# A change to a kernel

A Trainium2 kernel in raw Bass. Each change is traced through the code before it is run; then its result is given, and at the end why.

## The reference

~~~python
import numpy as np
import jax
import jax.numpy as jnp
def _softmax(x, axis=-1):
    return jax.nn.softmax(x, axis=axis)
def _gelu(x):
    return jax.nn.gelu(x, approximate=True)
def _silu(x):
    return jax.nn.silu(x)
def _sigmoid(x):
    return jax.nn.sigmoid(x)
def _layernorm(x, axis=-1, eps=1e-05):
    m = jnp.mean(x, axis=axis, keepdims=True)
    v = jnp.var(x, axis=axis, keepdims=True)
    return (x - m) / jnp.sqrt(v + eps)
def _scatter_add(tgt, idx, src, axis=0):
    return tgt.at[idx].add(src)
def _segment_sum(src, seg, n):
    return jax.ops.segment_sum(src, seg, n)
kernel_name = 'mk_rec_standalone_d1_rec_r8_12985b'
def setup_inputs(seed: int=0):
    np.random.seed(seed)
    _w = jnp.asarray
    def _rec_inputs():
        import jax
        import jax.numpy as jnp
        _rk = jax.random.key(seed)
        r_ids = jax.random.randint(jax.random.fold_in(_rk, 1), (512, 32, 20), 0, 12500, jnp.int32)
        r_lengths = jax.random.randint(jax.random.fold_in(_rk, 2), (512, 32), 0, 21, jnp.int32)
        return (r_ids, r_lengths)
    r_ids, r_lengths = _rec_inputs()
    def _L0_rec_setup():
        import jax, jax.numpy as jnp
        import numpy as np
        B, F, V, L, E = (512, 32, 12500, 20, 64)
        key = jax.random.key(seed)
        k1, k2, k3 = jax.random.split(key, 3)
        ids = jax.random.randint(k1, (B, F, L), 0, V, dtype=jnp.int64)
        lengths = jax.random.randint(k2, (B, F), 0, L + 1, dtype=jnp.int64)
        tables = jax.random.normal(k3, (F, V, E), dtype=jnp.float32) * 0.02
        return {'ids': ids, 'lengths': lengths, 'tables': tables}
    _L0_rec_all = _L0_rec_setup()
    _L0_rec_in = {k: v for k, v in _L0_rec_all.items() if k in ('tables',)}
    del _L0_rec_all
    return {'r_ids': r_ids, 'r_lengths': r_lengths, 'L0_rec_tables': _L0_rec_in['tables']}
def reference(r_ids, r_lengths, L0_rec_tables):
    import jax
    import jax.numpy as jnp
    def _L0_rec_ref(ids, lengths, tables):
        import jax, jax.numpy as jnp
        import numpy as np
        B, F, V, L, E = (512, 32, 12500, 20, 64)
        F_, V_, E_ = tables.shape
        Bq, _, L_ = ids.shape
        flat = tables.reshape(F_ * V_, E_)
        offs = jnp.arange(F_, dtype=ids.dtype)[None, :, None] * V_
        emb = flat[ids + offs]
        mask = (jnp.arange(L_) < lengths[..., None]).astype(emb.dtype)
        pooled = jnp.einsum('bfle,bfl->bfe', emb, mask)
        out = pooled.reshape(Bq, F_ * E_)
        return jnp.nan_to_num(out)
    y = _L0_rec_ref(r_ids, r_lengths, L0_rec_tables)
    return y
_drawn_inputs = setup_inputs
def setup_inputs(seed=0):
    import zlib
    import numpy as np
    out = dict(_drawn_inputs(seed))
    spreads = {}
    factors = {}
    for name, (base, spread) in spreads.items():
        noise = np.random.default_rng([zlib.crc32(name.encode()), seed]).standard_normal(out[name].shape)
        drawn = base * np.exp(spread * noise) if base else spread * noise
        out[name] = jnp.asarray(drawn.astype(out[name].dtype))
    for name, factor in factors.items():
        out[name] = (out[name] * factor).astype(out[name].dtype)
    return out
~~~

## The kernel

This version passes the check below.

~~~python
from contextlib import ExitStack
import concourse.bass as bass
from concourse import mybir
P = 128
SLOTS = 4
SKIP = 1 << 22
FMAX = 3.4028234663852886e38
ALU = mybir.AluOpType
F32 = mybir.dt.float32
I32 = mybir.dt.int32
AX_X = mybir.AxisListType.X
def build_embedding_bag(nc, ids, lengths, tables, out):
    B, F, L = ids.shape
    _, V, E = tables.shape
    BLOCKS = B // P
    TILES = BLOCKS * F
    STEPS = TILES // SLOTS
    assert B % P == 0 and F % SLOTS == 0 and F * V + SKIP < 1 << 24
    table_rows = tables.rearrange("f v e -> (f v) e")
    ids_rows = ids.rearrange("(k p) f l -> p k (f l)", p=P)
    length_rows = lengths.rearrange("(k p) f -> p k f", p=P)
    out_rows = out.rearrange("(k p) n -> k p n", p=P)
    with ExitStack() as ctx:
        def sb(name, shape, dt):
            return ctx.enter_context(nc.sbuf_tensor(name, shape, dt))
        def sem(name):
            return ctx.enter_context(nc.semaphore(name))
        id_tile = sb("id_tile", [P, BLOCKS, F * L], I32)
        len_tile = sb("len_tile", [P, BLOCKS, F], I32)
        first_row = sb("first_row", [P, F, L], I32)
        position = sb("position", [P, F, L], I32)
        masked = sb("masked", [P, F, L], I32)
        row_of = sb("row_of", [P, TILES, L], I32)
        row_now = sb("row_now", [P, SLOTS, L], I32)
        rows = sb("rows", [P, SLOTS, L * E], F32)
        pooled = sb("pooled", [P, BLOCKS, F * E], F32)
        clamped = sb("clamped", [P, F * E], F32)
        is_number = sb("is_number", [P, F * E], I32)
        result = sb("result", [P, BLOCKS, F * E], F32)
        ids_in = sem("ids_in")
        lengths_in = sem("lengths_in")
        iotas_done = sem("iotas_done")
        index_step = sem("index_step")
        buffer_ready = [sem(f"buffer_ready{s}") for s in range(SLOTS)]
        rows_in = [sem(f"rows_in{s}") for s in range(SLOTS)]
        fill_begun = sem("fill_begun")
        pooled_done = sem("pooled_done")
        clean_step = sem("clean_step")
        block_done = sem("block_done")
        stored = sem("stored")
        block = ctx.enter_context(nc.Block())
        @block.sync
        def _(sp):
            sp.dma_start(id_tile[:], ids_rows).then_inc(ids_in, 16)
            sp.dma_start(len_tile[:], length_rows).then_inc(lengths_in, 16)
            for k in range(BLOCKS):
                sp.wait_ge(block_done, k + 1)
                sp.dma_start(out_rows[k], result[:, k, :]).then_inc(stored, 16)
            sp.wait_ge(stored, 16 * BLOCKS)
        @block.gpsimd
        def _(pool):
            nc.gpsimd.iota(first_row[:], pattern=[[V, F], [0, L]], base=0, channel_multiplier=0).then_inc(iotas_done, 1)
            nc.gpsimd.iota(position[:], pattern=[[0, F], [1, L]], base=0, channel_multiplier=0).then_inc(iotas_done, 1)
            last_row = pool.to_reg(F * V - 1)
            with pool.Fori(0, STEPS) as step:
                for s in range(SLOTS):
                    pool.wait_ge(buffer_ready[s], step + 1)
                    pool.sem_inc(fill_begun, 1)
                    for l in range(L):
                        nc.gpsimd.indirect_dma_start(
                            out=rows[:, s, l * E:(l + 1) * E], out_offset=None, in_=table_rows,
                            in_offset=bass.IndirectOffsetOnAxis(ap=row_now[:, s, l:l + 1], axis=0),
                            bounds_check=last_row, oob_is_err=False).then_inc(rows_in[s], 16)
        @block.vector
        def _(dve):
            dve.wait_ge(iotas_done, 2)
            dve.wait_ge(ids_in, 16)
            dve.wait_ge(lengths_in, 16)
            n = 0
            for k in range(BLOCKS):
                idx = row_of[:, k * F:(k + 1) * F, :]
                lens = len_tile[:, k, :].unsqueeze(2).to_broadcast([P, F, L])
                nc.vector.tensor_tensor(masked[:], position[:], lens, ALU.is_ge).then_inc(index_step, 1)
                nc.vector.tensor_tensor(idx, id_tile[:, k, :].rearrange("p (f l) -> p f l", l=L), first_row[:],
                                        ALU.add).then_inc(index_step, 1)
                n += 2
                dve.wait_ge(index_step, n)
                nc.vector.scalar_tensor_tensor(out=idx, in0=masked[:], scalar=float(SKIP), in1=idx,
                                               op0=ALU.mult, op1=ALU.add).then_inc(index_step, 1)
                n += 1
                dve.wait_ge(index_step, n)
            for s in range(SLOTS):
                nc.vector.memset(rows[:, s, :], 0.0).then_inc(index_step, 1)
                n += 1
                dve.wait_ge(index_step, n)
                nc.vector.tensor_copy(row_now[:, s, :], row_of[:, s, :]).then_inc(buffer_ready[s], 1)
            def pool_tile(step, s):
                t = step * SLOTS + s
                dve.wait_ge(rows_in[s], (step + 1) * 16 * L)
                nc.vector.tensor_reduce(
                    out=pooled[:].rearrange("p k (f e) -> p (k f) e", e=E)[:, bass.ds(t, 1), :].rearrange("p a e -> p (a e)"),
                    in_=rows[:, s, :].rearrange("p (l e) -> p e l", e=E), axis=AX_X, op=ALU.add).then_inc(pooled_done, 1)
                dve.wait_ge(pooled_done, t + 1)
            with dve.Fori(0, STEPS - 1) as step:
                for s in range(SLOTS):
                    pool_tile(step, s)
                    nc.vector.memset(rows[:, s, :], 0.0).then_inc(index_step, 1)
                    dve.wait_ge(index_step, step * SLOTS + (n + s + 1))
                    nc.vector.tensor_copy(row_now[:, s, :],
                                          row_of[:, bass.ds((step + 1) * SLOTS + s, 1), :].rearrange("p a l -> p (a l)")
                                          ).then_inc(buffer_ready[s], 1)
            for s in range(SLOTS):
                pool_tile(STEPS - 1, s)
            c = 0
            for k in range(BLOCKS):
                nc.vector.memset(result[:, k, :], 0.0).then_inc(clean_step, 1)
                nc.vector.tensor_scalar(clamped[:], pooled[:, k, :], FMAX, -FMAX, ALU.min, ALU.max).then_inc(clean_step, 1)
                nc.vector.tensor_tensor(is_number[:], pooled[:, k, :], pooled[:, k, :], ALU.is_equal).then_inc(clean_step, 1)
                c += 3
                dve.wait_ge(clean_step, c)
                nc.vector.copy_predicated(result[:, k, :], is_number[:], clamped[:]).then_inc(block_done, 1)
                dve.wait_ge(block_done, k + 1)
_INS = ["r_ids", "r_lengths", "L0_rec_tables"]
def kernel(**inputs):
    import numpy as _np
    import concourse.bacc as _bacc
    from concourse import mybir as _mybir
    from concourse.bass_utils import run_bass_kernel_spmd as _run
    nc = _bacc.Bacc("TRN2", target_bir_lowering=False, num_devices=1)
    arrays, args = {}, []
    for name in _INS:
        a = _np.ascontiguousarray(inputs[name])
        arrays[f"in_{name}_dram"] = a
        args.append(nc.dram_tensor(f"in_{name}_dram", a.shape, _mybir.dt.from_np(a.dtype), kind="ExternalInput").ap())
    B, F, _ = inputs["r_ids"].shape
    E = inputs["L0_rec_tables"].shape[2]
    out = nc.dram_tensor("out_0_dram", (B, F * E), _mybir.dt.float32, kind="ExternalOutput").ap()
    build_embedding_bag(nc, *args, out)
    r = _run(nc, [arrays], core_ids=[0])
    return r.results[0]["out_0_dram"]
~~~

## The check

Each version is built for the chip and then run in the instruction-level simulator with its race detector on. The run must end, and the outputs must be finite and agree with the reference within bounds. A version can fail by a data race, a semaphore race, a deadlock, NaN or inf, wrong values, a read of memory that it has not written, or a refusal by the build. The simulator fills memory that was never written with NaN and refuses most reads of bytes that still belong to an earlier tile.

## Change 1, to the kernel above

~~~diff
--- before.py
+++ after.py
@@ -2,139 +2,448 @@
 import concourse.bass as bass
 from concourse import mybir
 P = 128
-SLOTS = 4
+M = 20
+ROUNDS = 4
+TRIO = 3
+GROUP = 2 * TRIO
+SETS = 3
+CHUNKS = 7
+PER_CHUNK = 6
+SLOTS = 3
+CLEAN = 256
+LAG = 2
 SKIP = 1 << 22
 FMAX = 3.4028234663852886e38
+MAGIC = 12582912.0
 ALU = mybir.AluOpType
+ACT = mybir.ActivationFunctionType
 F32 = mybir.dt.float32
+F16 = mybir.dt.float16
+BF16 = mybir.dt.bfloat16
 I32 = mybir.dt.int32
 AX_X = mybir.AxisListType.X
-def build_embedding_bag(nc, ids, lengths, tables, out):
+def geometry(B, V):
+    J = -(-V // P)
+    HALF = B // 2
+    return J, HALF, 1 + CHUNKS * PER_CHUNK
+def build_embedding_bag(nc, ids, lengths, tables, lookup_ids, lookup_lengths, lookup_place, ramps, fold, out):
     B, F, L = ids.shape
     _, V, E = tables.shape
+    J, HALF, GROUPS = geometry(B, V)
+    G = F - M
     BLOCKS = B // P
-    TILES = BLOCKS * F
-    STEPS = TILES // SLOTS
-    assert B % P == 0 and F % SLOTS == 0 and F * V + SKIP < 1 << 24
+    FPR = M // ROUNDS
+    PHASES = 2 * FPR
+    WIDE = J * TRIO
+    JC = J // CHUNKS
+    CE = JC * E
+    PADDED = GROUPS * GROUP
+    PIECES = G * E // CLEAN
+    assert BLOCKS == ROUNDS and M % ROUNDS == 0 and J % CHUNKS == 0 and JC % 2 == 0 and G % SLOTS == 0
+    assert PADDED >= HALF and TRIO * L <= 64 and WIDE <= 512 and HALF <= 256 and 2 * E == P
+    assert (M - 1) * V + J * P <= F * V and F * V + SKIP < 1 << 24
     table_rows = tables.rearrange("f v e -> (f v) e")
-    ids_rows = ids.rearrange("(k p) f l -> p k (f l)", p=P)
-    length_rows = lengths.rearrange("(k p) f -> p k f", p=P)
     out_rows = out.rearrange("(k p) n -> k p n", p=P)
+    half_rows = out.rearrange("(h k p) n -> h p k n", h=2, p=P)
     with ExitStack() as ctx:
         def sb(name, shape, dt):
             return ctx.enter_context(nc.sbuf_tensor(name, shape, dt))
+        def psum(name, shape, dt):
+            return ctx.enter_context(nc.psum_tensor(name, shape, dt))
         def sem(name):
             return ctx.enter_context(nc.semaphore(name))
-        id_tile = sb("id_tile", [P, BLOCKS, F * L], I32)
-        len_tile = sb("len_tile", [P, BLOCKS, F], I32)
-        first_row = sb("first_row", [P, F, L], I32)
-        position = sb("position", [P, F, L], I32)
-        masked = sb("masked", [P, F, L], I32)
-        row_of = sb("row_of", [P, TILES, L], I32)
+        counts = [sb(f"counts{h}", [P, J, PADDED], BF16) for h in range(2)]
+        table = sb("table", [P, 2, J * E], F32)
+        low = sb("low", [P, J * E], BF16)
+        onehot_p = sb("onehot_p", [P, SETS, P], BF16)
+        onehot_j = sb("onehot_j", [P, SETS, WIDE], BF16)
+        ramp = sb("ramp", [P, P + WIDE], F16)
+        place = sb("place", [P, 2], F32)
+        p_of = sb("p_of", [P, M * 2 * GROUPS], F32)
+        j_of = sb("j_of", [P, M * 2 * GROUPS], F32)
+        folder = sb("folder", [P, E], F32)
+        sums_sb = sb("sums_sb", [P, 2, HALF], F32)
+        clean = sb("clean", [P, 2, 2 * E], F32)
+        row_of = sb("row_of", [P, BLOCKS * G + SLOTS, L], I32)
         row_now = sb("row_now", [P, SLOTS, L], I32)
         rows = sb("rows", [P, SLOTS, L * E], F32)
-        pooled = sb("pooled", [P, BLOCKS, F * E], F32)
-        clamped = sb("clamped", [P, F * E], F32)
-        is_number = sb("is_number", [P, F * E], I32)
-        result = sb("result", [P, BLOCKS, F * E], F32)
-        ids_in = sem("ids_in")
-        lengths_in = sem("lengths_in")
+        gathered = sb("gathered", [P, G * E], F32)
+        gathered_clean = sb("gathered_clean", [P, G * E], F32)
+        zero = sb("zero", [P, CLEAN], F32)
+        is_nan = sb("is_nan", [P, CLEAN], I32)
+        N = M * 2 * GROUPS
+        scratch = counts[1][:].rearrange("p a b -> p (a b)").bitcast(I32)
+        at = [0]
+        def piece(n, dt=I32):
+            at[0] += n
+            v = scratch[:, at[0] - n:at[0]]
+            return v if dt == I32 else v.bitcast(dt)
+        look_id, look_len = piece(N), piece(N)
+        work_a, work_b = piece(N, F32), piece(N, F32)
+        id_tile = piece(BLOCKS * G * L).rearrange("p (k n) -> p k n", k=BLOCKS)
+        len_tile = piece(BLOCKS * G).rearrange("p (k n) -> p k n", k=BLOCKS)
+        first_row = piece(G * L).rearrange("p (f l) -> p f l", l=L)
+        position = piece(G * L).rearrange("p (f l) -> p f l", l=L)
+        masked = piece(G * L).rearrange("p (f l) -> p f l", l=L)
+        pairs = [psum(f"pairs{s}", [P, 2, 512], F32) for s in range(SETS)]
+        sums = psum("sums", [P, 2, 256], F32)
+        folded = psum("folded", [P, 2, 256], F32)
+        inputs_in = sem("inputs_in")
+        lookups_in = sem("lookups_in")
+        gather_in = sem("gather_in")
         iotas_done = sem("iotas_done")
-        index_step = sem("index_step")
+        table_in = [sem(f"table_in{c}") for c in range(CHUNKS)]
+        table_landed = sem("table_landed")
+        onehots_ready = [sem(f"onehots_ready{s}") for s in range(SETS)]
+        counted = [sem(f"counted{s}") for s in range(SETS)]
+        set_free = [sem(f"set_free{s}") for s in range(SETS)]
+        rest_done = sem("rest_done")
+        parts_ready = sem("parts_ready")
+        table_used = sem("table_used")
+        sums_done = sem("sums_done")
+        sums_saved = sem("sums_saved")
+        folded_done = sem("folded_done")
+        folded_read = sem("folded_read")
+        cleaned = sem("cleaned")
+        stored = [sem(f"stored{h}") for h in range(2)]
+        vec = sem("vec")
+        clean_step = sem("clean_step")
+        clean_checked = sem("clean_checked")
+        buffer_zeroed = sem("buffer_zeroed")
         buffer_ready = [sem(f"buffer_ready{s}") for s in range(SLOTS)]
+        fill_begun = sem("fill_begun")
         rows_in = [sem(f"rows_in{s}") for s in range(SLOTS)]
-        fill_begun = sem("fill_begun")
-        pooled_done = sem("pooled_done")
-        clean_step = sem("clean_step")
-        block_done = sem("block_done")
-        stored = sem("stored")
+        added = sem("added")
+        gathered_ready = sem("gathered_ready")
+        gathered_stored = sem("gathered_stored")
+        def set_of(ph, g):
+            return (ph + g) % SETS
+        def uses(rnd, ph, c, i, s):
+            per_round = sum(set_of(a, g) == s for a in range(PHASES) for g in range(GROUPS))
+            before = sum(set_of(a, g) == s for a in range(ph) for g in range(GROUPS))
+            inside = sum(set_of(ph, g) == s for g in range(1 + i))
+            return rnd * per_round + c * (PER_CHUNK // SETS) + (before + inside)
         block = ctx.enter_context(nc.Block())
         @block.sync
         def _(sp):
-            sp.dma_start(id_tile[:], ids_rows).then_inc(ids_in, 16)
-            sp.dma_start(len_tile[:], length_rows).then_inc(lengths_in, 16)
-            for k in range(BLOCKS):
-                sp.wait_ge(block_done, k + 1)
-                sp.dma_start(out_rows[k], result[:, k, :]).then_inc(stored, 16)
-            sp.wait_ge(stored, 16 * BLOCKS)
+            sp.dma_start(look_id, lookup_ids).then_inc(lookups_in, 16)
+            sp.dma_start(look_len, lookup_lengths).then_inc(lookups_in, 16)
+            sp.dma_start(ramp[:], ramps).then_inc(inputs_in, 16)
+            sp.dma_start(place[:], lookup_place).then_inc(inputs_in, 16)
+            sp.dma_start(folder[:], fold).then_inc(inputs_in, 16)
+            def load(f, c, wait=True):
+                if wait and c == CHUNKS - 1:
+                    sp.wait_ge(sums_done, 2 * f)
+                elif wait:
+                    sp.wait_ge(table_used, (f - 1) * (CHUNKS - 1) + (c + 1))
+                src = table_rows[bass.ds(f * V, J * P), :].rearrange("(p j) e -> p (j e)", j=J)
+                sp.dma_start(table[:, 0, c * CE:(c + 1) * CE], src[:, c * CE:(c + 1) * CE]).then_inc(table_in[c], 16)
+            def report(f, c):
+                sp.wait_ge(table_in[c], f * 16 + 16)
+                sp.sem_inc(table_landed, 1)
+            def store(f, h):
+                sp.wait_ge(cleaned, 2 * f + (h + 1))
+                dst = half_rows[h][:, :, bass.ds(f * E, E)]
+                sp.dma_start(dst, clean[:, h, :].rearrange("p (k e) -> p k e", e=E)).then_inc(stored[h], 16)
+            for c in range(CHUNKS):
+                load(0, c, wait=False)
+            for c in range(CHUNKS):
+                report(0, c)
+            with sp.Fori(1, M) as f:
+                for c in range(CHUNKS):
+                    load(f, c)
+                    if c:
+                        report(f, c - 1)
+                report(f, CHUNKS - 1)
+                store(f - 1, 0)
+                store(f - 1, 1)
+            store(M - 1, 0)
+            store(M - 1, 1)
+            for h in range(2):
+                sp.wait_ge(stored[h], 16 * M)
         @block.gpsimd
         def _(pool):
-            nc.gpsimd.iota(first_row[:], pattern=[[V, F], [0, L]], base=0, channel_multiplier=0).then_inc(iotas_done, 1)
-            nc.gpsimd.iota(position[:], pattern=[[0, F], [1, L]], base=0, channel_multiplier=0).then_inc(iotas_done, 1)
+            nc.gpsimd.iota(first_row, pattern=[[V, G], [0, L]], base=M * V, channel_multiplier=0).then_inc(iotas_done, 1)
+            nc.gpsimd.iota(position, pattern=[[0, G], [1, L]], base=0, channel_multiplier=0).then_inc(iotas_done, 1)
             last_row = pool.to_reg(F * V - 1)
-            with pool.Fori(0, STEPS) as step:
-                for s in range(SLOTS):
-                    pool.wait_ge(buffer_ready[s], step + 1)
+            with pool.Fori(0, ROUNDS) as rnd:
+                for t in range(G):
+                    s = t % SLOTS
+                    pool.wait_ge(buffer_ready[s], rnd * (G // SLOTS) + (t // SLOTS + 1))
                     pool.sem_inc(fill_begun, 1)
                     for l in range(L):
                         nc.gpsimd.indirect_dma_start(
                             out=rows[:, s, l * E:(l + 1) * E], out_offset=None, in_=table_rows,
                             in_offset=bass.IndirectOffsetOnAxis(ap=row_now[:, s, l:l + 1], axis=0),
                             bounds_check=last_row, oob_is_err=False).then_inc(rows_in[s], 16)
+        @block.scalar
+        def _(act):
+            ids_rows = ids[:, M:F, :].rearrange("(k p) f l -> p k (f l)", p=P)
+            len_rows = lengths[:, M:F].rearrange("(k p) f -> p k f", p=P)
+            act.dma_start(id_tile, ids_rows).then_inc(gather_in, 16)
+            act.dma_start(len_tile, len_rows).then_inc(gather_in, 16)
+            def save_counts(rnd, ph, c, i):
+                s = set_of(ph, i + 1)
+                g = PER_CHUNK * c + (i + 1)
+                act.wait_ge(counted[s], uses(rnd, ph, c, i, s) + 1)
+                dst = counts[ph % 2][:, :, bass.ds(g * GROUP, GROUP)].rearrange("p j (t b) -> p t j b", t=2)
+                src = pairs[s][:, :, 0:WIDE].rearrange("p t (j b) -> p t j b", b=TRIO)
+                nc.scalar.activation(dst, src, ACT.Copy).then_inc(set_free[s], 1)
+            def save_sums(q, h):
+                act.wait_ge(sums_done, q + 1)
+                nc.scalar.activation(sums_sb[:, h, :], sums[:, h, 0:HALF], ACT.Copy).then_inc(sums_saved, 1)
+            def store_gathered(rnd):
+                act.wait_ge(gathered_ready, rnd * PIECES + PIECES)
+                dst = out_rows[bass.ds(rnd, 1), :, M * E:F * E].rearrange("a p n -> (a p) n")
+                act.dma_start(dst, gathered_clean[:]).then_inc(gathered_stored, 16)
+            def round_(rnd, first):
+                for ph in range(PHASES):
+                    q = rnd * PHASES + ph
+                    save_counts(rnd, ph, 0, -1)
+                    if ph == 1 and not first:
+                        store_gathered(rnd - 1)
+                    with act.Fori(0, CHUNKS) as c:
+                        for i in range(PER_CHUNK - 1):
+                            save_counts(rnd, ph, c, i)
+                    if not (first and ph == 0):
+                        save_sums(q - 1, (ph - 1) % 2)
+            round_(0, True)
+            with act.Fori(1, ROUNDS) as rnd:
+                round_(rnd, False)
+            save_sums(2 * M - 1, 1)
+            store_gathered(ROUNDS - 1)
+            act.wait_ge(gathered_stored, 16 * ROUNDS)
+        @block.tensor
+        def _(pe):
+            pe.wait_ge(inputs_in, 48)
+            def count(rnd, ph, c, i):
+                s = set_of(ph, i + 1)
+                n = uses(rnd, ph, c, i, s)
+                pe.wait_ge(onehots_ready[s], n + 1)
+                if not (isinstance(n, int) and n == 0):
+                    pe.wait_ge(set_free[s], n)
+                for t in range(2):
+                    last = nc.tensor.matmul(pairs[s][:, t, 0:WIDE], onehot_p[64 * t:64 * t + 64, s, :],
+                                            onehot_j[64 * t:64 * t + 64, s, :], start=True, stop=True)
+                last.then_inc(counted[s], 1)
+            parts = table[:].bitcast(BF16).rearrange("p t (j e x) -> p t j e x", e=E, x=2)
+            def multiply(h, j0, j1, used):
+                for j in range(j0, j1):
+                    for x, part in enumerate((parts[:, 0, j, :, 1], parts[:, 1, j, :, 1],
+                                              low[:, j * E:(j + 1) * E])):
+                        n = 3 * j + x
+                        r = 64 * (n % 2)
+                        last = nc.tensor.matmul(sums[r:r + E, h, 0:HALF], part, counts[h][:, j, 0:HALF],
+                                                start=(n < 2), stop=(n >= 3 * J - 2))
+                if j1 == J:
+                    last.then_inc(sums_done, 1)
+                elif used:
+                    last.then_inc(table_used, 1)
+            def fold_sums(q, h):
+                pe.wait_ge(sums_saved, q + 1)
+                if not (isinstance(q, int) and q < 2):
+                    pe.wait_ge(cleaned, q - 1)
+                for k in range(HALF // P):
+                    last = nc.tensor.matmul(folded[:, h, k * E:(k + 1) * E], sums_sb[:, h, k * P:(k + 1) * P],
+                                            folder[:], start=True, stop=True)
+                last.then_inc(folded_done, 1)
+            def phase(rnd, ph, with_counts=True, with_products=True, with_fold=True):
+                q = rnd * PHASES + ph
+                h = (ph - 1) % 2
+                if with_counts:
+                    count(rnd, ph, 0, -1)
+                if with_products:
+                    for s in range(SETS):
+                        pe.wait_ge(set_free[s], uses(rnd, ph, 0, -2, s))
+                    if not (isinstance(q, int) and q < 3):
+                        pe.wait_ge(sums_saved, q - 2)
+                for c in range(CHUNKS):
+                    for i in range(PER_CHUNK):
+                        if with_counts:
+                            count(rnd, ph, c, i)
+                        if with_products and i % 3 == 2:
+                            if h == 0 and i == 2:
+                                pe.wait_ge(parts_ready, rnd * (FPR * CHUNKS) + ((ph - 1) // 2 * CHUNKS + c + 1))
+                            half = JC // 2
+                            j0 = c * JC + (i // 3) * half
+                            multiply(h, j0, j0 + half, used=(h == 1 and i == 5))
+                    if c == 0 and with_fold:
+                        fold_sums(q - 2, ph % 2)
+            for ph in range(PHASES):
+                phase(0, ph, with_products=ph >= 1, with_fold=ph >= 2)
+            with pe.Fori(1, ROUNDS) as rnd:
+                for ph in range(PHASES):
+                    phase(rnd, ph)
+            phase(ROUNDS, 0, with_counts=False)
+            fold_sums(2 * M - 1, 1)
         @block.vector
         def _(dve):
+            n = [0]
+            def step(ins):
+                n[0] += 1
+                ins.then_inc(vec, 1)
+                dve.wait_ge(vec, n[0])
+            nc.vector.memset(zero[:], 0.0)
+            nc.vector.memset(row_of[:, BLOCKS * G:, :], 0)
+            for s in range(SLOTS):
+                nc.vector.memset(rows[:, s, :], 0.0)
             dve.wait_ge(iotas_done, 2)
-            dve.wait_ge(ids_in, 16)
-            dve.wait_ge(lengths_in, 16)
-            n = 0
+            dve.wait_ge(gather_in, 32)
             for k in range(BLOCKS):
-                idx = row_of[:, k * F:(k + 1) * F, :]
-                lens = len_tile[:, k, :].unsqueeze(2).to_broadcast([P, F, L])
-                nc.vector.tensor_tensor(masked[:], position[:], lens, ALU.is_ge).then_inc(index_step, 1)
-                nc.vector.tensor_tensor(idx, id_tile[:, k, :].rearrange("p (f l) -> p f l", l=L), first_row[:],
-                                        ALU.add).then_inc(index_step, 1)
-                n += 2
-                dve.wait_ge(index_step, n)
-                nc.vector.scalar_tensor_tensor(out=idx, in0=masked[:], scalar=float(SKIP), in1=idx,
-                                               op0=ALU.mult, op1=ALU.add).then_inc(index_step, 1)
-                n += 1
-                dve.wait_ge(index_step, n)
-            for s in range(SLOTS):
-                nc.vector.memset(rows[:, s, :], 0.0).then_inc(index_step, 1)
-                n += 1
-                dve.wait_ge(index_step, n)
-                nc.vector.tensor_copy(row_now[:, s, :], row_of[:, s, :]).then_inc(buffer_ready[s], 1)
-            def pool_tile(step, s):
-                t = step * SLOTS + s
-                dve.wait_ge(rows_in[s], (step + 1) * 16 * L)
-                nc.vector.tensor_reduce(
-                    out=pooled[:].rearrange("p k (f e) -> p (k f) e", e=E)[:, bass.ds(t, 1), :].rearrange("p a e -> p (a e)"),
-                    in_=rows[:, s, :].rearrange("p (l e) -> p e l", e=E), axis=AX_X, op=ALU.add).then_inc(pooled_done, 1)
-                dve.wait_ge(pooled_done, t + 1)
-            with dve.Fori(0, STEPS - 1) as step:
-                for s in range(SLOTS):
-                    pool_tile(step, s)
-                    nc.vector.memset(rows[:, s, :], 0.0).then_inc(index_step, 1)
-                    dve.wait_ge(index_step, step * SLOTS + (n + s + 1))
-                    nc.vector.tensor_copy(row_now[:, s, :],
-                                          row_of[:, bass.ds((step + 1) * SLOTS + s, 1), :].rearrange("p a l -> p (a l)")
-                                          ).then_inc(buffer_ready[s], 1)
-            for s in range(SLOTS):
-                pool_tile(STEPS - 1, s)
-            c = 0
-            for k in range(BLOCKS):
-                nc.vector.memset(result[:, k, :], 0.0).then_inc(clean_step, 1)
-                nc.vector.tensor_scalar(clamped[:], pooled[:, k, :], FMAX, -FMAX, ALU.min, ALU.max).then_inc(clean_step, 1)
-                nc.vector.tensor_tensor(is_number[:], pooled[:, k, :], pooled[:, k, :], ALU.is_equal).then_inc(clean_step, 1)
-                c += 3
-                dve.wait_ge(clean_step, c)
-                nc.vector.copy_predicated(result[:, k, :], is_number[:], clamped[:]).then_inc(block_done, 1)
-                dve.wait_ge(block_done, k + 1)
-_INS = ["r_ids", "r_lengths", "L0_rec_tables"]
-def kernel(**inputs):
-    import numpy as _np
-    import concourse.bacc as _bacc
-    from concourse import mybir as _mybir
-    from concourse.bass_utils import run_bass_kernel_spmd as _run
-    nc = _bacc.Bacc("TRN2", target_bir_lowering=False, num_devices=1)
-    arrays, args = {}, []
-    for name in _INS:
-        a = _np.ascontiguousarray(inputs[name])
-        arrays[f"in_{name}_dram"] = a
-        args.append(nc.dram_tensor(f"in_{name}_dram", a.shape, _mybir.dt.from_np(a.dtype), kind="ExternalInput").ap())
-    B, F, _ = inputs["r_ids"].shape
-    E = inputs["L0_rec_tables"].shape[2]
-    out = nc.dram_tensor("out_0_dram", (B, F * E), _mybir.dt.float32, kind="ExternalOutput").ap()
+                idx = row_of[:, k * G:(k + 1) * G, :]
+                lens = len_tile[:, k, :].unsqueeze(2).to_broadcast([P, G, L])
+                nc.vector.tensor_tensor(masked, position, lens, ALU.is_ge)
+                step(nc.vector.tensor_tensor(idx, id_tile[:, k, :].rearrange("p (f l) -> p f l", l=L), first_row, ALU.add))
+                step(nc.vector.scalar_tensor_tensor(out=idx, in0=masked, scalar=float(SKIP), in1=idx,
+                                                    op0=ALU.mult, op1=ALU.add))
+                if k == 0:
+                    for s in range(SLOTS):
+                        nc.vector.tensor_copy(row_now[:, s, :], row_of[:, s, :]).then_inc(buffer_ready[s], 1)
+            dve.wait_ge(inputs_in, 48)
+            dve.wait_ge(lookups_in, 32)
+            step(nc.vector.tensor_scalar(work_a, look_id, 1.0 / J, 0.5 / J - 0.5, ALU.mult, ALU.add))
+            step(nc.vector.tensor_scalar(p_of[:], work_a, MAGIC, MAGIC, ALU.add, ALU.subtract))
+            step(nc.vector.scalar_tensor_tensor(out=work_b, in0=p_of[:], scalar=-float(J), in1=look_id,
+                                                op0=ALU.mult, op1=ALU.add))
+            step(nc.vector.tensor_scalar(work_a, work_b, float(TRIO), place[:, 1:2], ALU.mult, ALU.add))
+            step(nc.vector.scalar_tensor_tensor(out=j_of[:], in0=look_len, scalar=place[:, 0:1], in1=work_a,
+                                                op0=ALU.is_gt, op1=ALU.mult))
+            def onehots(rnd, ph, c, i):
+                s = set_of(ph, i + 1)
+                k = uses(rnd, ph, c, i, s)
+                if not (isinstance(k, int) and k == 0):
+                    dve.wait_ge(counted[s], k)
+                col = rnd * (PHASES * GROUPS) + c * PER_CHUNK + (ph * GROUPS + i + 1)
+                nc.vector.tensor_scalar(onehot_p[:, s, :], ramp[:, 0:P], p_of[:, bass.ds(col, 1)], None, ALU.is_equal)
+                nc.vector.tensor_scalar(onehot_j[:, s, :], ramp[:, P:], j_of[:, bass.ds(col, 1)], None,
+                                        ALU.is_equal).then_inc(onehots_ready[s], 1)
+            def save_counts(rnd, ph, c, i):
+                s = set_of(ph, i + 1)
+                g = PER_CHUNK * c + (i + 1)
+                dve.wait_ge(counted[s], uses(rnd, ph, c, i, s) + 1)
+                dst = counts[ph % 2][:, :, bass.ds(g * GROUP, GROUP)].rearrange("p j (t b) -> p t j b", t=2)
+                src = pairs[s][:, :, 0:WIDE].rearrange("p t (j b) -> p t j b", b=TRIO)
+                nc.vector.tensor_copy(dst, src).then_inc(set_free[s], 1)
+            high_of_table = table[:, 0, :].bitcast(BF16).rearrange("p (n x) -> p n x", x=2)[:, :, 1]
+            high_of_rest = table[:, 1, :].bitcast(BF16).rearrange("p (n x) -> p n x", x=2)[:, :, 1]
+            def cut_rest(f, c):
+                sl = bass.ds(c * CE, CE)
+                dve.wait_ge(table_landed, f * CHUNKS + c + 1)
+                nc.vector.tensor_tensor(table[:, 1, sl], table[:, 0, sl], high_of_table[:, sl],
+                                        ALU.subtract).then_inc(rest_done, 1)
+            def cut_low(f, c):
+                sl = bass.ds(c * CE, CE)
+                dve.wait_ge(rest_done, f * CHUNKS + c + 1)
+                nc.vector.tensor_tensor(low[:, sl], table[:, 1, sl], high_of_rest[:, sl],
+                                        ALU.subtract).then_inc(parts_ready, 1)
+            def cleaning(dst, src, k):
+                w = dst.shape[1]
+                nc.vector.tensor_tensor(is_nan[:, 0:w], src, src, ALU.not_equal).then_inc(clean_step, 1)
+                nc.vector.tensor_scalar(dst, src, FMAX, -FMAX, ALU.min, ALU.max).then_inc(clean_step, 1)
+                dve.wait_ge(clean_step, k * 2 + 2)
+                dve.sem_inc(clean_checked, 1)
+                return nc.vector.copy_predicated(dst, is_nan[:, 0:w], zero[:, 0:w])
+            def clean_half(rnd, ph):
+                q = rnd * PHASES + (ph - 2)
+                h = ph % 2
+                if not (isinstance(q, int) and q == 0):
+                    dve.wait_ge(cleaned, q)
+                dve.wait_ge(folded_done, q + 1)
+                f = rnd * FPR + (ph // 2 - 1)
+                if not (isinstance(f, int) and f == 0):
+                    dve.wait_ge(stored[h], f * 16)
+                nc.vector.tensor_copy(clean[:, h, :], folded[:, h, 0:2 * E]).then_inc(folded_read, 1)
+                dve.wait_ge(folded_read, q + 1)
+                cleaning(clean[:, h, :], clean[:, h, :], q + rnd * PIECES).then_inc(cleaned, 1)
+            def clean_gathered(rnd):
+                if not (isinstance(rnd, int) and rnd == 0):
+                    dve.wait_ge(gathered_stored, rnd * 16)
+                dve.wait_ge(cleaned, rnd * PHASES + (PHASES - 2))
+                for m in range(PIECES):
+                    sl = slice(m * CLEAN, (m + 1) * CLEAN)
+                    if m:
+                        dve.wait_ge(gathered_ready, rnd * PIECES + m)
+                    cleaning(gathered_clean[:, sl], gathered[:, sl],
+                             rnd * (PHASES + PIECES) + (PHASES - 2 + m)).then_inc(gathered_ready, 1)
+            def add_rows(rnd, t):
+                s = t % SLOTS
+                k = rnd * G + t
+                if t == 0 and not (isinstance(rnd, int) and rnd == 0):
+                    dve.wait_ge(gathered_ready, rnd * PIECES)
+                dve.wait_ge(rows_in[s], rnd * (G // SLOTS * 16 * L) + (t // SLOTS + 1) * 16 * L)
+                nc.vector.tensor_reduce(out=gathered[:, t * E:(t + 1) * E],
+                                        in_=rows[:, s, :].rearrange("p (l e) -> p e l", e=E),
+                                        axis=AX_X, op=ALU.add).then_inc(added, 1)
+                dve.wait_ge(added, k + 1)
+                nc.vector.memset(rows[:, s, :], 0.0).then_inc(buffer_zeroed, 1)
+                dve.wait_ge(buffer_zeroed, k + 1)
+                nc.vector.tensor_copy(row_now[:, s, :], row_of[:, bass.ds(k + SLOTS, 1), :].rearrange("p a l -> p (a l)")
+                                      ).then_inc(buffer_ready[s], 1)
+            def chunk(rnd, ph, c, cut):
+                f = rnd * FPR + ph // 2
+                for i in range(PER_CHUNK):
+                    onehots(rnd, ph, c, i)
+                    if cut is not None and i == 0:
+                        cut_rest(f, c + cut)
+                    if cut is not None and i == 3:
+                        cut_low(f, c + cut)
+                save_counts(rnd, ph, c, PER_CHUNK - 1)
+            def round_(rnd, first):
+                t = 0
+                for ph in range(PHASES):
+                    onehots(rnd, ph, 0, -1)
+                    for lo, hi in ((0, LAG), (LAG, CHUNKS)):
+                        cut = {(0, LAG): -LAG, (1, 0): CHUNKS - LAG}.get((ph % 2, lo))
+                        if first and ph == 0 and lo == 0:
+                            for c in range(lo, hi):
+                                chunk(rnd, ph, c, cut)
+                        else:
+                            with dve.Fori(lo, hi) as c:
+                                chunk(rnd, ph, c, cut)
+                        while t < G and t * 2 * PHASES // G <= 2 * ph + (lo > 0):
+                            add_rows(rnd, t)
+                            t += 1
+                        if lo == 0 and not (first and ph < 2):
+                            clean_half(rnd, ph)
+                clean_gathered(rnd)
+            round_(0, True)
+            with dve.Fori(1, ROUNDS) as rnd:
+                round_(rnd, False)
+            clean_half(ROUNDS, 0)
+            clean_half(ROUNDS, 1)
+def kernel(r_ids, r_lengths, L0_rec_tables):
+    import numpy as np
+    import concourse.bacc as bacc
+    from concourse.bass_utils import run_bass_kernel_spmd
+    ids, lengths, tables = (np.ascontiguousarray(a) for a in (r_ids, r_lengths, L0_rec_tables))
+    B, F, L = ids.shape
+    _, V, E = tables.shape
+    J, HALF, GROUPS = geometry(B, V)
+    def by_group(a):
+        padded = np.zeros((2, GROUPS * GROUP, M, L), a.dtype)
+        padded[:, :HALF] = a.reshape(2, HALF, M, L)
+        there = np.zeros((2, 64, M, 2, GROUPS), a.dtype)
+        there[:, :TRIO * L] = padded.reshape(2, GROUPS, 2, TRIO, M, L).transpose(2, 3, 5, 4, 0, 1).reshape(
+            2, TRIO * L, M, 2, GROUPS)
+        return there.reshape(P, M * 2 * GROUPS)
+    place = np.zeros((2, 64, 2), np.float32)
+    place[:, :, 0] = 1 << 20
+    place[:, :TRIO * L, 0] = np.arange(TRIO * L) % L
+    place[:, :TRIO * L, 1] = 1 + np.arange(TRIO * L) // L
+    ramps = np.concatenate([np.arange(P), 1 + np.arange(J * TRIO)]).astype(np.float16)
+    arrays = {
+        "ids": ids,
+        "lengths": lengths,
+        "tables": tables,
+        "lookup_ids": by_group(ids[:, :M]),
+        "lookup_lengths": by_group(np.broadcast_to(lengths[:, :M, None], (B, M, L))),
+        "lookup_place": place.reshape(P, 2),
+        "ramps": np.tile(ramps, (P, 1)),
+        "fold": np.tile(np.eye(E, dtype=np.float32), (2, 1)),
+    }
+    nc = bacc.Bacc("TRN2", target_bir_lowering=False, num_devices=1)
+    args = [nc.dram_tensor(n, a.shape, mybir.dt.from_np(a.dtype), kind="ExternalInput").ap()
+            for n, a in arrays.items()]
+    out = nc.dram_tensor("out", (B, F * E), F32, kind="ExternalOutput").ap()
     build_embedding_bag(nc, *args, out)
-    r = _run(nc, [arrays], core_ids=[0])
-    return r.results[0]["out_0_dram"]
+    return run_bass_kernel_spmd(nc, [arrays], core_ids=[0]).results[0]["out"]
~~~

### Trace

1. Hunks in order.
 - Constants: M=20 features go through one-hot matmuls, and 12 stay gathered. SETS=3, CHUNKS=7, PER_CHUNK=6, SLOTS 4→3.
 - Buffers: two count tables, `table`/`low` splits and scratch aliased onto `counts[1]`. PSUM holds `pairs0..2`, `sums` and `folded`.
 - Semaphores: per-set `onehots_ready`/`counted`/`set_free`, plus chains for table parts, sums, folds, cleaning and stores.
 - Sync: streams table chunks, stores halves. Pool: gathers 12 features over 4 rounds.
 - Scalar (new): saves counts and sums, stores gathered. Tensor (new): counts, products, folds.
 - Vector: index preparation, one-hots, splits, cleaning, gather sums.
 - Host: permuted lookups, ramps, fold matrix.

2. Shapes: J=98, HALF=256, GROUPS=43, G=12, FPR=5, PHASES=10, WIDE=294, JC=14, CE=896, PADDED=258, PIECES=3. Every assert holds. Feature 19 reads rows 237500 to 250043, inside 400000.

3. SBUF bytes per partition.
 - counts 101136, table 50176, low 12544, one-hots 768+1764, ramp 844, place 8, `p_of`/`j_of` 13760.
 - folder 256, sums_sb 2048, clean 1024, row_of 4080, row_now 240, rows 15360, gathered pair 6144, zero and is_nan 2048. Sum 212200.
 - The Trainium skill gives about 208 KiB usable. Rounding each tensor to 32 bytes adds 152, giving 212352. It fits with about 500 bytes spare; builder constants are not printed.

4. PSUM: `pairs` is 3 × 4 KiB = 6 banks. `sums` [P,2,256] fp32 is 2 KiB, one bank, and `folded` is one bank, so 8 in all. Both halves of `sums` lie in one bank, as do both halves of `folded`. This needs tracing.

5. Scratch aliasing: 4·1720+960+48+3·240 = 8608 words of 12642. Does a phase-1 count save overwrite live scratch? Every Vector preparation step runs before the first `onehots`, and the last `step(...)` waits on `vec`. Count saves need `counted`, which needs `onehots_ready`. Closed.

6. Indices: `p_of` rounds p+(j+0.5)/98−0.5 with MAGIC, whose margin 0.005 exceeds fp32 error. `j_of` is 3j+1+b, or 0 where masked, and the ramp starts at 1. Ramp values up to 294 are exact in fp16. `col` = 86·feature+43·half+group, matching `by_group`. Counts up to 20 are exact in bf16, and the three truncated parts restore fp32. Values are right.

7. Set counters: uses per round are 144, 143, 143, and each chunk adds 2 per set. `count` waits `set_free[s] >= n`, so Scalar and Vector increments of one `set_free` are serialized through Tensor. At a round boundary g=42 of phase 9 is set 0 and so is the next g=0. Vector's save at the chunk end precedes the next `onehots`, so there is no cycle.

8. Table streaming: does `cut_rest` for feature f overwrite parts that Tensor still multiplies for f−1? It waits `table_landed`, which follows `load(f,c)`, which follows `table_used` or, for c=6, `sums_done >= 2*f`. Ordered.
 For a deadlock: phase 2f chunk 2 cuts chunk 0, whose report follows `load(f,1)`. That needs only products of chunk 1, whose one-hots are already issued. Chunks 5 and 6 are cut in the odd phase. No cycle.

9. Gather: `buffer_ready` is waited at 4·rnd+t//3+1, and `rows_in` at 1280·rnd+320·(t//3+1). Row index k+3 peaks at 50 of 51. `rows` is zeroed before `row_now` is renewed. Cleaning numbers: round 0 uses 0..7 then 8..10, round 1 starts at 11, and the tail starts at 50; they agree with `clean_step`.

10. `sums`, steady state. Phase q multiplies into half (q−1)%2, and Scalar's `save_sums(q-1, ...)` reads it at the end of its phase q. Tensor then enters phase q+1 and writes the other half of the same bank. The explicit wait is `pe.wait_ge(sums_saved, q - 2)`, which at phase q+1 asks only q−1 saves, leaving out the one just started.
 Does anything else order them? The first multiply follows `count(i=2)`, which reuses the set of g=0. Its `set_free` comes from Scalar's `save_counts(rnd, ph, 0, -1)`, issued after `save_sums`. The ScalarE queue is strict FIFO in the Trainium skill, so the read is over. Closed by the count at i=2.

11. `sums`, final phase: `phase(ROUNDS, 0, with_counts=False)`, q=40, h=1.
 - No `count` runs, so the ordering of step 10 is absent.
 - The waits are `set_free` for all uses through phase 39 and `sums_saved >= 38`.
 - Phase 39 wrote half 0 and raised `sums_done` to 39. Scalar then runs `save_sums(38, 0)`, reading `sums[:, 0, 0:HALF]` on 128 partitions, which would raise `sums_saved` to 39.
 - All of Scalar's phase-39 `set_free` increments precede that read, so they do not cover it.
 - `parts_ready` is waited only for h==0. `fold_sums(38, 0)` waits `sums_saved >= 39`, but it stands after both multiplies of c=0.
 So 42 matmuls into `sums[r:r+E, 1, :]` have no order against the Scalar read of `sums[:, 0, :]`. Bytes differ, but the bank and all four quadrants are the same.

12. Does it overlap in time as well? Both the Scalar read and Tensor's next product start once phase 39's last product is done, unless a `set_free` arrives late. Vector's last save precedes that end, since counts (c=6, i=5) come before the final multiplies. The Trainium skill says a TensorE write and a ScalarE read on one bank × quadrant collide even at disjoint columns. The overlap is near certain.

13. `folded` at the tail: `fold_sums(39, 1)` waits `cleaned >= 38`, so Vector's copy of index 38 from half 0 is not formally ordered before the write to half 1. Six chunks of products lie between them, so an actual overlap is unlikely. In earlier phases `onehots_ready` orders the same pair.

14. Remaining: `sums_sb` reuse is ordered, since `sums_done >= q+1` follows the fold of q−2. `start` in one half clears only bits of a group that has finished, so values stand. The row tiles t=0 and t=1 write separate banks. Output columns 0..1279 and 1280..2047 are disjoint.

15. Weighing: space is narrow but adds up, and values and waits trace through. A concrete fault is the tail phase, where dropping the counts drops the only ordering between Scalar's read of `sums` half 0 and Tensor's write of half 1 in the same bank. A check at bank level would report it; one by bytes alone would let the version through. The forecast is a PSUM bank conflict, with moderate confidence.

Verdict before the run: it fails with a data race (chance of passing: 42 in 100).

### Result

The version failed with a data race.

~~~text
PsumBankConflict: PSUM bank conflict (core 0): Activation READ(sums) and the earlier PE WRITE(sums) both use PSUM bank 6, partitions 0-31, and nothing orders them: the earlier instruction is PE instruction #15003 and engine Activation is only synchronized with PE instructions through #14982.
Prior Instruction I-11953 :  PE Matmult out=[dt.float32@sums_set+256:[[512, 64], [1, 256]]] in=[dt.bfloat16@counts1_set+1548:[[25284, 128], [1, 256]], dt.bfloat16@low_set+384:[[6272, 128], [1, 64]]] start_tensor_calc=False stop_tensor_calc=False tile_size=(128, 64) tile_position=(0, 0) 
Current Instruction I-2000 : ACT Activation wait:S[sums_done]>=R[Activation_tmp_1997] out=[dt.float32@sums_sb_set:[[512, 128], [1, 256]]] in=[dt.float32@sums_set:[[512, 128], [1, 256]], 0, 1, 0] func=ActivationFunctionType.Copy  update:S[sums_saved]++1
~~~

## Trying a fix

Step 11 found this fault: Activation I-2000 is `save_sums(38, 0)`, synchronized through #14982, phase 39's last product. PE #15003 is 21 matmuls later, the j=6 `low` product in phase 40's first multiply, into `sums` half 1. Step 13's tail `folded` pair has the same gap.

~~~diff
--- before.py
+++ after.py
@@ -257,5 +257,5 @@
                         pe.wait_ge(set_free[s], uses(rnd, ph, 0, -2, s))
                     if not (isinstance(q, int) and q < 3):
-                        pe.wait_ge(sums_saved, q - 2)
+                        pe.wait_ge(sums_saved, q - 2 if with_counts else q - 1)
                 for c in range(CHUNKS):
                     for i in range(PER_CHUNK):
@@ -276,4 +276,5 @@
                     phase(rnd, ph)
             phase(ROUNDS, 0, with_counts=False)
+            pe.wait_ge(folded_read, 2 * M - 1)
             fold_sums(2 * M - 1, 1)
         @block.vector
~~~

The tail now asks for 39 saves, so the half 0 read ends before phase 40 multiplies; that save needs only phase 39. The wait for 39 `folded_read` increments orders Vector's copy of index 38 before the last fold, and that copy needs only fold 38. Neither wait closes a cycle or takes space. The remaining risk is a fault in the tail's stores or in the values, which the stopped run did not reach. Chance of passing: 86 in 100.

The patched version passed the check.

The run confirms that the patched version passes; it was not run on a chip. The patch cures the fault. It gives up the overlap of save 38 with phase 40's first multiply, and of copy 38 with the last fold. The `folded_read` hunk was not tested alone. The forecast's "that copy needs only fold 38" is false: `clean_half(ROUNDS, 0)` also waits `cleaned` >= 38 and `stored[0]` >= 304.

## Why change 1 failed

The deciding rule is the message's own: two engines that use one PSUM bank on shared partitions need an order between them, whether or not the bytes meet. The kernel before the change used no PSUM. In the changed kernel's earlier phases the `set_free` wait of `count` at i=2 gave that order.

The PSUM page says such a pair collides even at disjoint columns, with status 1004 and mostly wrong reads. Overlap on a chip is likely; not run.

The trace in hindsight. The forecast was right. Step 11 decided it, and it holds: the tail's waits leave out the save then running. Of its 42 matmuls before `fold_sums`, the message names the last one of the first 21.

The result settles step 15's doubt whether the checker works by bank or by bytes, and step 3's fit, since the build ran. Step 10's closure is consistent: the reported pair is the tail's. Step 12's "near certain" overlap in time is an estimate, not run.

Step 13's pair, Vector's copy of index 38 against `fold_sums(39, 1)`, is unordered in the failing version's waits, but no run reported it. The patched version orders it with the wait on `folded_read`.

To carry over. When a pipelined loop has a peeled last phase that skips some work, list the waits that the skipped work carried and recheck each pair of accesses that they ordered. In PSUM, count two engines on one bank and a shared 32-partition quadrant as such a pair, disjoint columns included.
